# FFN blocks: down product split into high and low passes, some transposes moved later, and the last chunk's copy, update and store cut into halves

A Trainium2 kernel in raw Bass, reviewed for correctness before it was run.

## The reference

~~~python
import numpy as np
import jax
import jax.numpy as jnp
def _softmax(x, axis=-1):
    return jax.nn.softmax(x, axis=axis)
def _gelu(x):
    return jax.nn.gelu(x, approximate=True)
def _silu(x):
    return jax.nn.silu(x)
def _sigmoid(x):
    return jax.nn.sigmoid(x)
def _layernorm(x, axis=-1, eps=1e-05):
    m = jnp.mean(x, axis=axis, keepdims=True)
    v = jnp.var(x, axis=axis, keepdims=True)
    return (x - m) / jnp.sqrt(v + eps)
def _scatter_add(tgt, idx, src, axis=0):
    return tgt.at[idx].add(src)
def _segment_sum(src, seg, n):
    return jax.ops.segment_sum(src, seg, n)
kernel_name = 'mk_macaron_d1_jaxref_r8_170949'
def setup_inputs(seed: int=0):
    np.random.seed(seed)
    _w = jnp.asarray
    def _L0_attn_setup():
        import jax, jax.numpy as jnp
        import numpy as np
        DIM = 256
        HEADS = 16
        HEAD_DIM = DIM // HEADS
        RANK = 16
        ALPHA = 8.0
        SCALING = ALPHA / RANK
        SCALE = HEAD_DIM ** (-0.5)
        def lora_linear(x, W, b, Bm, Am):
            out = jnp.einsum('bld,od->blo', x, W) + b
            upd = jnp.einsum('blr,or->blo', jnp.einsum('bld,rd->blr', x, Bm), Am)
            return out + SCALING * upd
        def _split(t):
            B, L, D = t.shape
            return t.reshape(B, L, HEADS, HEAD_DIM).transpose(0, 2, 1, 3)
        key = jax.random.key(seed)
        ks = jax.random.split(key, 20)
        B, L = (4, 256)
        x = jax.random.normal(ks[0], (B, L, DIM), dtype=jnp.float32)
        s = 0.02
        inp = {'x': x}
        for i, name in enumerate(['q', 'k', 'v', 'o']):
            inp[f'W{name}'] = jax.random.normal(ks[1 + 4 * i], (DIM, DIM), jnp.float32) * s
            inp[f'b{name}'] = jax.random.normal(ks[2 + 4 * i], (DIM,), jnp.float32) * s
            inp[f'B{name}'] = jax.random.normal(ks[3 + 4 * i], (RANK, DIM), jnp.float32) * s
            inp[f'A{name}'] = jax.random.uniform(ks[4 + 4 * i], (DIM, RANK), jnp.float32, -0.1, 0.1)
        return inp
    _L0_attn_in = _L0_attn_setup()
    def _L0_ffn_setup():
        import jax, jax.numpy as jnp
        import numpy as np
        HIDDEN = 256
        INTER = 1024
        RETRIEVAL = 128
        NUM_EXPERTS = 512
        NUM_KEYS = 64
        TOP_K = 8
        B, S = (4, 256)
        key = jax.random.key(seed)
        ks = jax.random.split(key, 8)
        sc = 0.02
        return {'hidden_states': jax.random.normal(ks[0], (B, S, HIDDEN), jnp.float32), 'W_q': jax.random.normal(ks[1], (HIDDEN, RETRIEVAL), jnp.float32) * sc, 'keys': jax.random.normal(ks[2], (2, RETRIEVAL // 2, NUM_KEYS), jnp.float32) * sc, 'down_embed': jax.random.normal(ks[3], (NUM_EXPERTS, HIDDEN), jnp.float32) * sc, 'up_embed': jax.random.normal(ks[4], (NUM_EXPERTS, HIDDEN), jnp.float32) * sc, 'gate_w': jax.random.normal(ks[5], (HIDDEN, INTER), jnp.float32) * sc, 'up_w': jax.random.normal(ks[6], (HIDDEN, INTER), jnp.float32) * sc, 'down_w': jax.random.normal(ks[7], (INTER, HIDDEN), jnp.float32) * sc}
    _L0_ffn_in = _L0_ffn_setup()
    _d = {'L0_attn_x': _L0_attn_in['x'], 'L0_attn_Wq': _L0_attn_in['Wq'], 'L0_attn_bq': _L0_attn_in['bq'], 'L0_attn_Bq': _L0_attn_in['Bq'], 'L0_attn_Aq': _L0_attn_in['Aq'], 'L0_attn_Wk': _L0_attn_in['Wk'], 'L0_attn_bk': _L0_attn_in['bk'], 'L0_attn_Bk': _L0_attn_in['Bk'], 'L0_attn_Ak': _L0_attn_in['Ak'], 'L0_attn_Wv': _L0_attn_in['Wv'], 'L0_attn_bv': _L0_attn_in['bv'], 'L0_attn_Bv': _L0_attn_in['Bv'], 'L0_attn_Av': _L0_attn_in['Av'], 'L0_attn_Wo': _L0_attn_in['Wo'], 'L0_attn_bo': _L0_attn_in['bo'], 'L0_attn_Bo': _L0_attn_in['Bo'], 'L0_attn_Ao': _L0_attn_in['Ao'], 'L0_ffn_W_q': _L0_ffn_in['W_q'], 'L0_ffn_keys': _L0_ffn_in['keys'], 'L0_ffn_down_embed': _L0_ffn_in['down_embed'], 'L0_ffn_up_embed': _L0_ffn_in['up_embed'], 'L0_ffn_gate_w': _L0_ffn_in['gate_w'], 'L0_ffn_up_w': _L0_ffn_in['up_w'], 'L0_ffn_down_w': _L0_ffn_in['down_w']}
    _x0 = _d['L0_attn_x']
    _d['L0_attn_x'] = jax.random.normal(jax.random.fold_in(jax.random.key(seed), 1), (2, 1024, 256), dtype=_x0.dtype)
    del _x0
    return _d
def reference(L0_attn_x, L0_attn_Wq, L0_attn_bq, L0_attn_Bq, L0_attn_Aq, L0_attn_Wk, L0_attn_bk, L0_attn_Bk, L0_attn_Ak, L0_attn_Wv, L0_attn_bv, L0_attn_Bv, L0_attn_Av, L0_attn_Wo, L0_attn_bo, L0_attn_Bo, L0_attn_Ao, L0_ffn_W_q, L0_ffn_keys, L0_ffn_down_embed, L0_ffn_up_embed, L0_ffn_gate_w, L0_ffn_up_w, L0_ffn_down_w):
    def _L0_attn_ref(x, Wq, bq, Bq, Aq, Wk, bk, Bk, Ak, Wv, bv, Bv, Av, Wo, bo, Bo, Ao):
        import jax, jax.numpy as jnp
        import numpy as np
        DIM = 256
        HEADS = 16
        HEAD_DIM = DIM // HEADS
        RANK = 16
        ALPHA = 8.0
        SCALING = ALPHA / RANK
        SCALE = HEAD_DIM ** (-0.5)
        def lora_linear(x, W, b, Bm, Am):
            out = jnp.einsum('bld,od->blo', x, W) + b
            upd = jnp.einsum('blr,or->blo', jnp.einsum('bld,rd->blr', x, Bm), Am)
            return out + SCALING * upd
        def _split(t):
            B, L, D = t.shape
            return t.reshape(B, L, HEADS, HEAD_DIM).transpose(0, 2, 1, 3)
        q = _split(lora_linear(x, Wq, bq, Bq, Aq))
        k = _split(lora_linear(x, Wk, bk, Bk, Ak))
        v = _split(lora_linear(x, Wv, bv, Bv, Av))
        scores = jnp.einsum('bhqd,bhkd->bhqk', q, k) * SCALE
        attn = jax.nn.softmax(scores, axis=-1)
        out = jnp.einsum('bhqk,bhkd->bhqd', attn, v)
        B, H, L, hd = out.shape
        out = out.transpose(0, 2, 1, 3).reshape(B, L, H * hd)
        return lora_linear(out, Wo, bo, Bo, Ao)
    def _L0_ffn_ref(hidden_states, W_q, keys, down_embed, up_embed, gate_w, up_w, down_w):
        import jax, jax.numpy as jnp
        import numpy as np
        HIDDEN = 256
        INTER = 1024
        RETRIEVAL = 128
        NUM_EXPERTS = 512
        NUM_KEYS = 64
        TOP_K = 8
        B, S = (4, 256)
        b, s, h = hidden_states.shape
        n = b * s
        queries = (hidden_states @ W_q).reshape(2, n, RETRIEVAL // 2)
        routing = jnp.einsum('tnd,tdk->tnk', queries, keys)
        scores2, idx2 = jax.lax.top_k(routing, TOP_K)
        sx, sy = (scores2[0], scores2[1])
        ix, iy = (idx2[0], idx2[1])
        all_scores = (sx[:, :, None] + sy[:, None, :]).reshape(n, TOP_K * TOP_K)
        all_idx = (ix[:, :, None] * NUM_KEYS + iy[:, None, :]).reshape(n, TOP_K * TOP_K)
        scores, pk = jax.lax.top_k(all_scores, TOP_K)
        indices = jnp.take_along_axis(all_idx, pk, axis=-1)
        de = down_embed[indices]
        ue = up_embed[indices]
        x = hidden_states.reshape(n, h)
        ew = jnp.einsum('nh,nkh->nk', x, de)
        ew = jax.nn.silu(ew) * jax.nn.softmax(scores, axis=-1)
        experts_states = jnp.einsum('nk,nkh->nh', ew, ue).reshape(b, s, h)
        mlp = jax.nn.silu(x @ gate_w) * (x @ up_w) @ down_w
        return mlp.reshape(b, s, h) + experts_states
    x = L0_attn_x
    x = x + 0.5 * _L0_ffn_ref(_layernorm(x, axis=-1), L0_ffn_W_q, L0_ffn_keys, L0_ffn_down_embed, L0_ffn_up_embed, L0_ffn_gate_w, L0_ffn_up_w, L0_ffn_down_w)
    x = x + _L0_attn_ref(_layernorm(x, axis=-1), L0_attn_Wq, L0_attn_bq, L0_attn_Bq, L0_attn_Aq, L0_attn_Wk, L0_attn_bk, L0_attn_Bk, L0_attn_Ak, L0_attn_Wv, L0_attn_bv, L0_attn_Bv, L0_attn_Av, L0_attn_Wo, L0_attn_bo, L0_attn_Bo, L0_attn_Ao)
    x = x + 0.5 * _L0_ffn_ref(_layernorm(x, axis=-1), L0_ffn_W_q, L0_ffn_keys, L0_ffn_down_embed, L0_ffn_up_embed, L0_ffn_gate_w, L0_ffn_up_w, L0_ffn_down_w)
    return x
_drawn_inputs = setup_inputs
def setup_inputs(seed=0):
    import zlib
    import numpy as np
    out = dict(_drawn_inputs(seed))
    spreads = {}
    factors = {'L0_attn_Wq': 8.0,
     'L0_attn_bq': 8.0,
     'L0_attn_Bq': 8.0,
     'L0_attn_Aq': 8.0,
     'L0_attn_Wk': 8.0,
     'L0_attn_bk': 64.0,
     'L0_attn_Bk': 8.0,
     'L0_attn_Ak': 8.0,
     'L0_attn_Wv': 8.0,
     'L0_attn_bv': 8.0,
     'L0_attn_Bv': 8.0,
     'L0_attn_Av': 8.0,
     'L0_attn_Wo': 8.0,
     'L0_attn_bo': 23.312,
     'L0_attn_Bo': 8.0,
     'L0_attn_Ao': 8.0,
     'L0_ffn_W_q': 8.0,
     'L0_ffn_keys': 8.0,
     'L0_ffn_down_embed': 8.0,
     'L0_ffn_up_embed': 8.0}
    for name, (base, spread) in spreads.items():
        noise = np.random.default_rng([zlib.crc32(name.encode()), seed]).standard_normal(out[name].shape)
        drawn = base * np.exp(spread * noise) if base else spread * noise
        out[name] = jnp.asarray(drawn.astype(out[name].dtype))
    for name, factor in factors.items():
        out[name] = (out[name] * factor).astype(out[name].dtype)
    return out
~~~

## The kernel before

This version passed the check below.

Parts that the change does not touch are left out, as marked.

~~~python
from contextlib import ExitStack
import concourse.bass as bass
from concourse import mybir
F32 = mybir.dt.float32
F32R = mybir.dt.float32r
ALU = mybir.AluOpType
ACT = mybir.ActivationFunctionType
AXIS_X = mybir.AxisListType.X
ds = bass.ds
P = 128
BATCH, SEQ, DIM = 2, 1024, 256
TOKENS = BATCH * SEQ
KT = DIM // P
TILES = TOKENS // P
JT = SEQ // P
CHUNK = 512
CHUNKS = TOKENS // CHUNK
CT = CHUNK // P
HEADS, HD, RANK = 16, 16, 16
LORA_SCALE = 8.0 / RANK
SCORE_SCALE = HD ** -0.5
INTER, EXPERTS, KEYS, RETRIEVAL, TOP = 1024, 512, 64, 128, 8
GRID_ROWS = EXPERTS // KEYS
FT = INTER // P
ET = EXPERTS // P
UNITS = FT + ET
EPS = 1e-5
HALF_INTER = INTER // 2
# ... lines 29 to 35 left out
UNITS_ALL = CHUNKS * UNITS
HIDDEN_RING, SPLIT_RING = 3, 3
ROUTE_PAIRS = 2 * CHUNKS
EARLY_PAIRS = JT // 2
PAIR_TILES = 2
# ... lines 41 to 67 left out
def variances_on_vector(v, n, stats, some, batch):
# ... lines 69 to 71 left out
    done = batch * 7
    v.tensor_tensor(work[0], even_mean, odd_mean, ALU.add).then_inc(n.var_done, 1)
    v.tensor_tensor(work[1], even_mean, odd_mean, ALU.subtract).then_inc(n.var_done, 1)
    v.tensor_tensor(work[2], even_m2, odd_m2, ALU.add).then_inc(n.var_done, 1)
    v.wait_ge(n.var_done, done + 3)
    v.tensor_scalar(some(n.mean[:, :]), work[0], 0.5, None, ALU.mult).then_inc(n.var_done, 1)
    v.tensor_tensor(work[3], work[1], work[1], ALU.mult).then_inc(n.var_done, 1)
    v.wait_ge(n.var_done, done + 5)
    v.tensor_scalar(work[0], work[3], 0.25, EPS, ALU.mult, ALU.add).then_inc(n.var_done, 1)
    v.wait_ge(n.var_done, done + 6)
    v.scalar_tensor_tensor(out=some(n.var[:, :]), in0=work[2], scalar=1.0 / DIM, in1=work[0],
                           op0=ALU.mult, op1=ALU.add).then_inc(n.var_done, 1)
def deviations_on_gpsimd(pool, n, minus_half, some, batch):
    pool.wait_ge(n.var_done, (batch + 1) * 7)
    pool.tensor_tensor(some(n.rstd[:, :]), some(n.var[:, :]), some(minus_half), ALU.pow).then_inc(n.rstd_done, 1)
def normalize_on_vector(v, n, x_sb, q, tiles, batch):
    v.wait_ge(n.rstd_done, batch + 1)
    if q >= 2:
        v.wait_ge(n.turned, q - 1)
    for i, t in enumerate(tiles):
        v.tensor_scalar(n.xn[:, q % 2, i, :], x_sb[:, t, :], n.mean[:, t:t + 1], n.rstd[:, t:t + 1],
                        ALU.subtract, ALU.mult).then_inc(n.xn_done, 1)
def turn_on_tensor(pe, n, q, bank, ident):
    pe.wait_ge(n.xn_done, (q + 1) * PAIR_TILES)
    for k in range(KT):
        for i in range(PAIR_TILES):
            at = (k * PAIR_TILES + i) * P
            turned = pe.transpose(bank[:, at:at + P], n.xn[:, q % 2, i, k * P:(k + 1) * P], ident)
    turned.then_inc(n.turned, 1)
def by_halves(bank):
    return bank.rearrange("p (k i s) -> p k i s", k=KT, i=PAIR_TILES)
def by_features(bank):
    return bank.rearrange("p (k s) -> p k s", k=KT)
class FfnWeights:
    PARTS = ("gate", "up")
    PIECES = ("gate0", "up0", "late0", "gate1", "up1") + tuple(f"late{i}" for i in range(1, JT))
    ON_VECTOR = "up0"
    AGAIN = ("gate0", "gate1", "up0", "up1") + tuple(f"late{i}" for i in range(JT))
    def __init__(self, sem, blocks):
# ... lines 111 to 118 left out
        self.again_hi, self.again_lo = sem("again_hi"), sem("again_lo")
    def late_hi(self, i):
        return self.late[0][i // (JT // 2)][:, i % (JT // 2), :]
    def late_lo(self, i):
        return self.late[1][i // (JT // 2)][:, i % (JT // 2), :]
    def stand(self, early, middle, late):
# ... lines 125 to 183 left out
class RawProjections:
    def __init__(self, nc, scope, sem, space):
# ... lines 186 to 192 left out
        self.hi = {p: scope.enter_context(nc.sbuf_tensor(f"w{p}_hi", [P, KT, DIM], F32R)) for p in "qkv"}
        self.lo = {p: scope.enter_context(nc.sbuf_tensor(f"w{p}_lo", [P, KT, DIM], F32R)) for p in "qkv"}
# ... lines 195 to 203 left out
    def update_on_tensor(self, pe, i, bank):
# ... lines 205 to 207 left out
        for k in range(KT):
            update = pe.matmul(bank[:, k * DIM:(k + 1) * DIM], self.lora_b[p][:, k * P:(k + 1) * P], self.lora_a[p],
                               start=True, stop=True)
        update.then_inc(self.update_ready, 1)
    def sum_on_vector(self, v, i, bank):
        p = "qkv"[i]
        v.wait_ge(self.update_ready, i + 1)
        v.scalar_tensor_tensor(out=self.whole[p], in0=by_features(bank), scalar=LORA_SCALE,
                               in1=self.whole[p], op0=ALU.mult, op1=ALU.add).then_inc(self.whole_done, 1)
    def round_on_scalar(self, act, i):
        p = "qkv"[i]
# ... lines 219 to 227 left out
class OutputProjection:
    def __init__(self, nc, sem):
        with ExitStack() as scope:
            def sb(name, shape):
                return scope.enter_context(nc.sbuf_tensor(name, shape, F32))
# ... lines 233 to 263 left out
class FfnSpace:
    def __init__(self, nc, sem_of, name):
        with ExitStack() as scope:
            def sb(n, shape, dt=F32):
                return scope.enter_context(nc.sbuf_tensor(f"{name}_{n}", shape, dt))
            def psum(n):
                return scope.enter_context(nc.psum_tensor(f"{name}_{n}", [P, 2, CHUNK], F32))
# ... lines 271 to 305 left out
class LastMix:
    def __init__(self, sem, mixed, turned, inverse, mixed_out, group_out, attn_out):
        self.mixed, self.rows, self.inverse, self.attn_out = mixed, turned, inverse, attn_out
        self.mixed_out, self.group_out = mixed_out, group_out
        self.turned, self.copied, self.inverted = sem("last_turned"), sem("last_copied"), sem("last_inverted")
    def turn_on_tensor(self, pe, bank, ident):
        pe.wait_ge(self.mixed_out, GROUPS)
        for qt in range(JT // 2):
            turn = pe.transpose(bank[:, qt * P:(qt + 1) * P], self.mixed[:, qt * P:(qt + 1) * P], ident)
        turn.then_inc(self.turned, 1)
    def copy_on_scalar(self, act, bank):
        act.wait_ge(self.turned, 1)
        act.wait_ge(self.group_out, 2 * (GROUPS - 2))
        act.activation(self.rows.rearrange("p t a b -> p (t a b)"), bank, ACT.Copy).then_inc(self.copied, 1)
    def write_on_vector(self, v):
# ... lines 321 to 323 left out
        for j in range(2):
            at = (SLOTS - 1) * 2 * HD + j * HD
            v.tensor_tensor(
# ... lines 327 to 329 left out
                .broadcast_to([P, 2, JT // 2, HD]),
                ALU.mult).then_inc(self.group_out, 1)
def ffn_block(block, sem_of, dram, keep, weights, layer, norm, space, raw=None, proj=None, project=None, last=None):
    first = layer == 0
    x_sb, ident = keep["x"], keep["ident"]
    name = f"ffn{layer}"
    DOWN_LAG = 2
    SCORE_STEPS, SCALE_STEPS = 11, 3
    PIECES = weights.PIECES
# ... lines 339 to 345 left out
    total, inverse, row_exp, inside, outside, ones = s.total, s.inverse, s.row_exp, s.inside, s.outside, s.ones
    gate_ps, up_ps, mix_ps, out_ps = s.gate_ps, s.up_ps, s.mix_ps, s.out_ps
    full_done, rows_done, rows_out = s.full_done, s.rows_done, s.rows_out
    if first:
        wq_rows = hidden[0:RETRIEVAL // 2, 0, :].rearrange("p (h x) -> p h x", h=2)
        keys_sb = hidden[0:RETRIEVAL // 2, 1, 0:2 * KEYS].rearrange("p (t k) -> p t k", t=2)
        wq_in, keys_in = sem("wq_in"), sem("keys_in")
        x_in = [sem(f"x_in{i}") for i in range(CHUNKS)]
        ident_zero, folded, fold_out = sem("ident_zero"), sem("folded"), sem("fold_out")
    weights.stand([sums[:, i, :, :, :].rearrange("p h a b -> p (h a b)") for i in range(2)],
                  [mix[:, i, :, :].rearrange("p h e -> p (h e)") for i in range(2)],
                  [out_rows[:, i, :] for i in range(2)])
    ones_set = sem("ones_set")
    scored, route_exp, scaled, grid_done = sem("scored"), sem("route_exp"), sem("scaled"), sem("grid_done")
    blended, clip_done, mix_turned = sem("blended"), sem("clip_done"), sem("mix_turned")
    gate_ready, up_ready = sem("gate_ready"), sem("up_ready")
    tanh_done, gated_done, hidden_done = sem("tanh_done"), sem("gated_done"), sem("hidden_done")
    hidden_hi_done, hidden_lo_done = sem("hidden_hi_done"), sem("hidden_lo_done")
    down_done = sem("down_done")
    out_copied, out_turned, x_updated, stored = sem("out_copied"), sem("out_turned"), sem("x_updated"), sem("stored")
    def tiles_of(j):
        return j, JT + j
    if first:
        ROUTE_AT = [[max(c * UNITS - 4, 0) + i for i in range(8)] for c in range(CHUNKS)]
    else:
        ROUTE_AT = [[3, 4, 4, 5, 5, 6, 6, 7], [12, 13, 14, 15, 16, 17, 18, 18]]
        ROUTE_AT += [[c * UNITS - 4 + i for i in range(8)] for c in (2, 3)]
    def routing_beside(u):
        return [(c, i) for c in range(CHUNKS) for i, at in enumerate(ROUTE_AT[c]) if at == u]
    PAIR_AT = (1, 8, 15, 27)
    def pair_beside(u, later):
        return PAIR_AT.index(u - later) if not first and u - later in PAIR_AT else None
    def pair_bank(p, second):
        return (up_ps if p == 1 else mix_ps)[:, second, :]
    def pair_tiles(a, p):
        return a[:, JT + 2 * p:JT + 2 * p + 2]
# ... lines 382 to 391 left out
    TURN_AT = {0: 4, 1: 5, 8: 6, 9: 7} if first else {}
    ROWS_AT = {3: 4, 4: 5, 10: 6, 11: 7} if first else {}
    HI_AT = {0: 4, 1: 5, 8: 6, 9: 7} if first else {}
    ROUTES_AT = {4: 4, 5: 5, 11: 6, 12: 7} if first else {}
    LO_AT = {0: 4, 1: 5, 9: 6, 10: 7} if first else {}
    XN_AT = {2: 6, 3: 7} if first else {}
    SPLIT_AT = {0: 4, 1: 5, 2: 6, 3: 7, 4: 8, 5: 9, 6: 10, 7: 11}
    POST_TURN, POST_HI, POST_LO, POST_VAR, POST_RSTD, POST_XN = 8, 8, 9, 3, 4, 6
    LORA_AT = 3 * UNITS + 5
# ... lines 401 to 406 left out
    def _(sp):
        if first:
# ... lines 409 to 412 left out
            def load_x(c):
                sp.dma_start(x_sb[:, c * CT:(c + 1) * CT, :], x_tiles[:, c * CT:(c + 1) * CT, :]
                             ).then_inc(x_in[c], 16)
            load_x(0)
            load_x(2)
            for piece in PIECES[:6]:
                weights.load(sp, dram, piece)
            load_x(1)
            load_x(3)
            raw.load(sp, dram)
            for piece in PIECES[6:]:
                weights.load(sp, dram, piece)
            proj.load_biases(sp, dram)
        else:
            out_tiles = dram["out"].rearrange("(t p) d -> p t d", p=P)
            for c in range(CHUNKS):
                sp.wait_ge(x_updated, (c + 1) * CT)
                sp.dma_start(out_tiles[:, c * CT:(c + 1) * CT, :], x_sb[:, c * CT:(c + 1) * CT, :]
                             ).then_inc(stored, 16)
            sp.wait_ge(stored, CHUNKS * 16)
    @block.tensor
    def _(pe):
        def turn(q):
            if 2 <= q < 6:
                pe.wait_ge(n.lo_done, q - 1)
            elif q >= 6:
                u = next(u for u in range(UNITS_ALL) if TURN_AT.get(u) == q or post_step(u, POST_TURN) == q)
                pe.wait_ge(hidden_done, u - 1)
            turn_on_tensor(pe, n, q, turn_bank(q), ident[:, :])
        def rows_product(j):
            pe.wait_ge(full_done, j + 1)
            if 2 <= j < EARLY_PAIRS:
                pe.wait_ge(rows_out, j - 1)
            if j >= EARLY_PAIRS:
                pe.wait_ge(n.lo_done, j + 1)
            routing_rows(pe, s, j, rows_bank(j), lambda i, k: keep["route_w"][:, k, i, :, :]
                         .rearrange("p h k -> p (h k)"))
        def turn_attention(p):
            if p == 0:
                pe.wait_ge(last.group_out, 2 * GROUPS)
# ... lines 453 to 455 left out
            else:
                pe.wait_ge(x_updated, (p - 1) * CT)
            project.turn_on_tensor(pe, JT // 2 + p, pair_bank(p, 0), last.attn_out, ident[:, :]
                                   ).then_inc(project.turned, 1)
        def output_product(p):
            pe.wait_ge(project.columns_done, p + 1)
# ... lines 462 to 496 left out
        def mix_bank_free(u):
# ... lines 498 to 506 left out
            else:
                pe.wait_ge(x_updated, c * CT)
                if first and c == CHUNKS - 1:
                    pe.wait_ge(raw.whole_done, 3)
# ... lines 511 to 529 left out
        def up(u):
# ... lines 531 to 536 left out
            product3(pe, up_ps[:, u % 2, :], up_weight(m), n.tokens(c)).then_inc(up_ready, 1)
        def turn_mix(u):
            e = u % UNITS - FT
            mix_bank_free(u)
            for jh in range(4):
                turned = pe.transpose(mix_ps[:, e % 2, jh * P:(jh + 1) * P],
                                      mix[:, jh // 2, jh % 2, e * P:(e + 1) * P], ident[:, :])
            turned.then_inc(mix_turned, 1)
        def down(u):
            c, m = divmod(u, UNITS)
            piece = (m if m < FT else m - FT + 12) // 2
            if first and c == 0 and m % 2 == 0:
                weights.wait_split(pe, f"late{piece}")
            if not first and c == 0 and m % 2 == 0:
                weights.wait_again(pe, f"late{piece}")
            if u == 0:
                pe.wait_ge(rows_out, EARLY_PAIRS)
                if not first:
                    pe.wait_ge(last.copied, 1)
            pe.wait_ge(hidden_lo_done, u + 1)
            for k in range(KT):
                at = slice(m % 2 * DIM + k * P, m % 2 * DIM + (k + 1) * P)
                w_hi, w_lo = weights.late_hi(piece)[:, at], weights.late_lo(piece)[:, at]
                x_hi, x_lo = hidden_hi[:, u % SPLIT_RING, :], hidden_lo[:, u % SPLIT_RING, :]
                pe.matmul(out_ps[:, k, :], w_hi, x_hi, start=(m == 0), stop=False)
                pe.matmul(out_ps[:, k, :], w_lo, x_hi, start=False, stop=False)
                out = pe.matmul(out_ps[:, k, :], w_hi, x_lo, start=False, stop=(m == UNITS - 1))
            out.then_inc(down_done, 1)
        def turn_out(c):
            pe.wait_ge(out_copied, (c + 1) * KT)
            pe.wait_ge(hidden_done, (c + 1) * UNITS)
            for tt in range(CT):
                for k in range(KT):
                    at = tt % 2 * DIM + k * P
                    turned = pe.transpose(mix_ps[:, tt // 2, at:at + P], out_rows[:, k, tt * P:(tt + 1) * P],
                                          ident[:, :])
            turned.then_inc(out_turned, 1)
        pe.wait_ge(keep["ident_done"], 2)
        if first:
            pe.wait_ge(wq_in, 16)
            pe.wait_ge(keys_in, 16)
            fold_ps = gate_ps[:, 0, :].rearrange("p (k t h y) -> p k t h y", k=KT, t=2, h=2)
            for half in range(2):
                for k in range(KT):
                    for t in range(2):
                        fold = pe.matmul(fold_ps[:, k, t, half, :], wq_rows[:, half, k * P:(k + 1) * P],
                                         keys_sb[:, t, :], start=True, stop=True)
            fold.then_inc(folded, 1)
            pe.wait_ge(fold_out, 1)
            turn(0)
            for j in range(1, EARLY_PAIRS):
                turn(j)
                rows_product(j - 1)
            rows_product(EARLY_PAIRS - 1)
        for u in range(UNITS_ALL):
            gate(u)
            if u == 0 and not first:
                pe.wait_ge(rows_out, JT // 2 - 1)
                last.turn_on_tensor(pe, out_ps[:, 0, :], ident[:, :])
            if pair_beside(u, 0) is not None:
                turn_attention(pair_beside(u, 0))
            if pair_beside(u, 2) is not None:
                turn_pair(pair_beside(u, 2))
            if u % UNITS < FT:
                up(u)
            else:
                turn_mix(u)
            if u in TURN_AT:
                turn(TURN_AT[u])
            if post_step(u, POST_TURN) is not None:
                turn(post_step(u, POST_TURN))
            if u in ROWS_AT:
                rows_product(ROWS_AT[u])
            if first and LORA_AT <= u < LORA_AT + 3:
                i = u - LORA_AT
                if i == 0:
                    pe.wait_ge(x_updated, 3 * CT)
                if i == 2:
                    pe.wait_ge(raw.whole_done, 1)
                raw.update_on_tensor(pe, i, mix_ps[:, i % 2, :])
            if u >= DOWN_LAG:
                if u % UNITS == DOWN_LAG and u > UNITS:
                    turn_out(u // UNITS - 1)
                down(u - DOWN_LAG)
            if pair_beside(u, 0) is not None:
                output_product(pair_beside(u, 0))
            if pair_beside(u, 2) is not None:
                pair_rows(pair_beside(u, 2))
        if first:
            for m in range(2):
                if m == 0:
                    pe.wait_ge(hidden_done, (CHUNKS - 1) * UNITS + FT)
                    pe.wait_ge(n.lo_done, JT + 2 * (CHUNKS - 1))
                proj.product_on_tensor(pe, m, up_ps[:, m, :])
        for u in range(UNITS_ALL - DOWN_LAG, UNITS_ALL):
            down(u)
        if first:
            pe.wait_ge(gated_done, UNITS_ALL)
            for m in range(2, PROJECTED):
                proj.product_on_tensor(pe, m, gate_ps[:, m - 2, :])
        turn_out(CHUNKS - 1)
    @block.scalar
    def _(act):
        def high_parts(q):
            act.wait_ge(n.turned, q + 1)
            if q < JT:
                if q >= 2:
# ... lines 644 to 656 left out
        def attention_columns(p):
            act.wait_ge(project.turned, p + 1)
            act.activation(project.columns_of(JT // 2 + p), pair_bank(p, 0), ACT.Copy
                           ).then_inc(project.columns_done, 1)
        def route_exps(c, jp):
            act.wait_ge(scored, (2 * c + jp + 1) * SCORE_STEPS)
            act.activation(expo[:, jp, :, :, :], expo[:, jp, :, :, :], ACT.Exp).then_inc(route_exp, 1)
            act.activation(top_exp[:, jp, :, :], top_exp[:, jp, :, :], ACT.Exp).then_inc(route_exp, 1)
        def gate_tanh(u):
            act.wait_ge(gate_ready, u + 1)
            if u >= 2:
                act.wait_ge(gated_done, u - 1)
            act.activation(tanh[:, u % 2, :], gate_ps[:, u % 2, :], ACT.Tanh, scale=0.5).then_inc(tanh_done, 1)
        def round_hidden(u):
            act.wait_ge(hidden_done, u + 1)
            if u >= SPLIT_RING:
                act.wait_ge(down_done, u - SPLIT_RING + 1)
            act.activation(hidden_hi[:, u % SPLIT_RING, :], hidden[:, u % HIDDEN_RING, :], ACT.Copy
                           ).then_inc(hidden_hi_done, 1)
        def copy_out(c):
            act.wait_ge(down_done, (c + 1) * UNITS)
            if c:
                act.wait_ge(out_turned, c)
            for k in range(KT):
                act.activation(out_rows[:, k, :], out_ps[:, k, :], ACT.Copy).then_inc(out_copied, 1)
        if first:
            act.wait_ge(folded, 1)
            act.activation(keep["route_w"][:, :, :, :, :].rearrange("p k t h y -> p (k t h y)"), gate_ps[:, 0, :],
                           ACT.Copy).then_inc(fold_out, 1)
            high_parts(0)
            weights.round_on_scalar(act, PIECES[0])
            for j in range(1, EARLY_PAIRS):
                high_parts(j)
                weights.round_on_scalar(act, PIECES[j])
                routes_out(j - 1)
            routes_out(EARLY_PAIRS - 1)
        for u in range(UNITS_ALL):
            if u == 1 and not first:
                act.wait_ge(weights.again_lo, len(weights.AGAIN))
            gate_tanh(u)
            if u == 0 and not first:
                last.copy_on_scalar(act, out_ps[:, 0, :])
            for c, i in routing_beside(u - 1):
# ... lines 700 to 783 left out
    def _(v):
        stats = keep["stats"]
        def statistics(t):
            v.bn_stats(stats[:, t, :], x_sb[:, t, :]).then_inc(keep["stats_done"], 1)
        def low_parts(q):
            v.wait_ge(n.hi_done, q + 1)
# ... lines 790 to 799 left out
        def add_pair(p):
            t = JT + 2 * p
            pair = x_sb[:, t:t + 2, :].rearrange("p i d -> p (i d)")
            v.wait_ge(project.out_ready, p + 1)
            v.tensor_tensor(pair, pair_bank(p, 1), pair, ALU.add).then_inc(project.x_done, 1)
            v.wait_ge(project.x_done, JT // 2 + p + 1)
            statistics(t)
            statistics(t + 1)
            v.wait_ge(keep["stats_done"], 2 * TILES + t + 2)
            variances_on_vector(v, n, stats, lambda a: pair_tiles(a, p), 1 + p)
        def r(c, jp):
            return routes[:, 2 * c + jp, :, :, :]
        def pair_sums(c, jp, h):
            v.tensor_tensor(sums[:, jp, h, :, :],
                            r(c, jp)[:, 0, h, 0:GRID_ROWS].unsqueeze(2).broadcast_to([P, GRID_ROWS, KEYS]),
                            r(c, jp)[:, 1, h, :].unsqueeze(1).broadcast_to([P, GRID_ROWS, KEYS]),
                            ALU.add).then_inc(scored, 1)
        def score_keys(c, jp):
            j = 2 * c + jp
# ... lines 819 to 826 left out
            v.tensor_tensor(pairs[:, jp, :, :, :],
                            best[:, jp, 0, :, :].unsqueeze(3).broadcast_to([P, 2, TOP, TOP]),
                            best[:, jp, 1, :, :].unsqueeze(2).broadcast_to([P, 2, TOP, TOP]),
                            ALU.add).then_inc(scored, 1)
            v.tensor_tensor(expo[:, jp, :, :, :].rearrange("p b h k -> p (b h) k"),
                            r(c, jp).rearrange("p b h k -> p (b h) k"),
# ... lines 833 to 843 left out
        def scale(c, jp):
# ... lines 845 to 850 left out
            v.tensor_tensor(row_exp[:, jp, :, :], expo[:, jp, 0, :, 0:GRID_ROWS],
                            inverse[:, jp, :].unsqueeze(2).broadcast_to([P, 2, GRID_ROWS]),
                            ALU.mult).then_inc(scaled, 1)
        def blend(c, jp):
            j = 2 * c + jp
# ... lines 856 to 863 left out
        ROUTING = (lambda c: score_keys(c, 0), lambda c: score_pairs(c, 0), lambda c: score_keys(c, 1),
                   lambda c: score_pairs(c, 1), lambda c: scale(c, 0), lambda c: scale(c, 1),
                   lambda c: blend(c, 0), lambda c: blend(c, 1))
        def low_part(u):
            v.wait_ge(hidden_hi_done, u + 1)
            if u >= SPLIT_RING:
                v.wait_ge(down_done, u - SPLIT_RING + 1)
            v.tensor_tensor(hidden_lo[:, u % SPLIT_RING, :], hidden[:, u % HIDDEN_RING, :],
                            hidden_hi[:, u % SPLIT_RING, :].bitcast(F32), ALU.subtract
                            ).then_inc(hidden_lo_done, 1)
        def unit(u):
# ... lines 875 to 878 left out
            v.scalar_tensor_tensor(out=gated[:, :], in0=tanh[:, u % 2, :], scalar=1.0,
                                   in1=gate_ps[:, u % 2, :], op0=ALU.add, op1=ALU.mult).then_inc(gated_done, 1)
            v.wait_ge(gated_done, u + 1)
            if u >= HIDDEN_RING:
                v.wait_ge(hidden_lo_done, u - HIDDEN_RING + 1)
            if m < FT:
                v.wait_ge(up_ready, c * FT + m + 1)
                v.tensor_tensor(hidden[:, u % HIDDEN_RING, :], gated[:, :], up_ps[:, u % 2, :],
                                ALU.mult).then_inc(hidden_done, 1)
                return
            e = m - FT
            v.wait_ge(mix_turned, c * ET + e + 1)
            v.tensor_tensor(hidden[:, u % HIDDEN_RING, :].rearrange("p (j i h) -> p j i h", j=2, h=2),
                            gated[:, :].rearrange("p (j i h) -> p j i h", j=2, h=2),
                            mix_ps[:, e % 2, :].rearrange("p (j h i) -> p j i h", j=2, h=2),
                            ALU.mult).then_inc(hidden_done, 1)
        def update(c):
            v.wait_ge(out_turned, c + 1)
            for tt in range(CT):
                v.scalar_tensor_tensor(out=x_sb[:, c * CT + tt, :],
                                       in0=mix_ps[:, tt // 2, tt % 2 * DIM:(tt % 2 + 1) * DIM], scalar=0.25,
                                       in1=x_sb[:, c * CT + tt, :], op0=ALU.mult, op1=ALU.add
                                       ).then_inc(x_updated, 1)
            if first:
                for tt in range(CT):
                    v.wait_ge(x_updated, c * CT + tt + 1)
                    statistics(c * CT + tt)
        if first:
            def look(c):
                v.wait_ge(x_in[c], 16)
                for t in range(c * CT, (c + 1) * CT):
                    statistics(t)
            look(0)
# ... lines 912 to 917 left out
            for j in range(EARLY_PAIRS):
# ... lines 919 to 925 left out
                if j + 2 < EARLY_PAIRS:
                    normalize(j + 2)
            v.wait_ge(keep["stats_done"], counted + TILES // 2)
            variances_on_vector(v, n, stats, lambda a: tiles_across(a, 1), 1)
            normalize(EARLY_PAIRS)
            normalize(EARLY_PAIRS + 1)
        else:
            last.write_on_vector(v)
            v.wait_ge(keep["x_biased"], CHUNKS)
        for u in range(UNITS_ALL):
            unit(u)
# ... lines 937 to 944 left out
            if first and u >= UNITS and u % UNITS == POST_VAR:
                c = u // UNITS - 1
                v.wait_ge(keep["stats_done"], TILES + (c + 1) * CT)
                variances_on_vector(v, n, stats, lambda a, c=c: tiles_along(a, c), 2 + c)
            if post_step(u, POST_XN) is not None:
                normalize(post_step(u, POST_XN))
            if pair_beside(u, 1) is not None:
                normalize(JT // 2 + pair_beside(u, 1))
            if pair_beside(u, 2) is not None:
                low_parts(JT // 2 + pair_beside(u, 2))
            for c, i in routing_beside(u):
                ROUTING[i](c)
            if first and LORA_AT <= u < LORA_AT + 3:
                raw.sum_on_vector(v, u - LORA_AT, mix_ps[:, (u - LORA_AT) % 2, :])
            if u % UNITS == DOWN_LAG and u > UNITS:
                update(u // UNITS - 1)
            if pair_beside(u, 0) is not None:
                add_pair(pair_beside(u, 0))
        low_part(UNITS_ALL - 1)
        if first:
            for m in range(PROJECTED):
                proj.low_on_vector(v, m, (up_ps, gate_ps)[m // 2][:, m % 2, :])
        update(CHUNKS - 1)
SLOTS = 4
GROUPS = SLOTS * KT * BATCH
HALF = SEQ // 2
STACK_ROWS = 3 * HD
SHIFT_ROW = STACK_ROWS
TILE_ROWS = 64
STACK_DMAS = 12
LAST = CHUNKS - 1
QK = 2 * KT * CHUNKS
PROJECTED = 4
def batch_of(g):
    return g // (GROUPS // BATCH)
def features_of(g):
    return g // SLOTS % KT
def space_of(g):
    return features_of(g) * BATCH + batch_of(g)
class Projections:
# ... lines 985 to 1004 left out
    def product_on_tensor(self, pe, m, bank):
# ... lines 1006 to 1008 left out
        pe.wait_ge(self.norm.lo_done, JT + 2 * (c + 1))
        product3(pe, bank, self.raw.split(p, slice(f * P, (f + 1) * P)), self.norm.tokens(c)).then_inc(self.ready, 1)
    def round_on_scalar(self, act, m, bank):
        p, f, _ = self.what(m)
# ... lines 1013 to 1016 left out
    def low_on_vector(self, v, m, bank):
# ... lines 1018 to 1022 left out
        v.scalar_tensor_tensor(out=lo, in0=bank, scalar=self.bias[p][:, f:f + 1], in1=hi.bitcast(F32),
                               op0=ALU.add, op1=ALU.subtract).then_inc(self.lo_done, 1)
    def value_rows_on_tensor(self, pe, t, bank):
        at = slice(t % CT * P, (t % CT + 1) * P)
# ... lines 1027 to 1055 left out
def attention_block(nc, block, sem, dram, keep, attn, proj, norm, halves, weights, project, later, later_space):
    KEY_TILES = SEQ // P
    STRIP = 32
    PAIRS = 2 * KEY_TILES
    SCORES = KEY_TILES * 2 * 2
    EARLY = 6
    RING, PROBS = 3, 2
    OUT_TURN_AT, MAX_TURN_AT = 2, 6
    COPY_AFTER = 3
    UPDATE_AT, TURN_ROWS_AT, PRODUCT_AT = 5, 3, 5
    FIRST_PAIR_AT = 9
    NORM_PAIRS = JT // 2
    LATER_TURNS, LATER_ROWS = (1, 2, 3, 4), (3, 4, 5, 6)
# ... lines 1069 to 1084 left out
    PLACE = {what: at for at, what in enumerate(ring_order())}
# ... lines 1086 to 1093 left out
    with ExitStack() as scope:
        def sb(n, shape, dt):
            return scope.enter_context(nc.sbuf_tensor(n, shape, dt))
        def psum(n, shape, dt):
            return scope.enter_context(nc.psum_tensor(n, shape, dt))
# ... lines 1099 to 1131 left out
        FRONT = [("product", m) for m in range(10)] + [("turn", 0), ("turn", 1), ("product", 10), ("product", 11)]
# ... lines 1133 to 1148 left out
        def _(sp):
# ... lines 1150 to 1169 left out
            load_maxima(0)
            sp.wait_ge(proj.rows_done, TILES)
            for s in (2, 3):
                stacks[s].load(sp, proj, s)
# ... lines 1174 to 1183 left out
        def _(pool):
# ... lines 1185 to 1207 left out
            def write_out(g):
# ... lines 1209 to 1213 left out
                for j in range(2):
                    at = s * 2 * HD + j * HD
                    pool.tensor_tensor(
# ... lines 1217 to 1219 left out
                        .broadcast_to([P, 2, KEY_TILES // 2, HD]),
                        ALU.mult).then_inc(group_out, 1)
            for g in range(SLOTS):
                load_values(g)
# ... lines 1224 to 1228 left out
            def add_update():
                pool.wait_ge(project.raw_in, 48)
                pool.wait_ge(ring_out, PLACE["update", 0] + 1)
                pool.tensor_tensor(project.w[:, :, :].rearrange("p k o -> p (k o)"),
                                   project.w[:, :, :].rearrange("p k o -> p (k o)"), project.rows[:, 0, :], ALU.add
                                   ).then_inc(project.whole_done, 1)
            def add_pair(r):
                pair = keep["x"][:, 2 * r:2 * r + 2, :].rearrange("p i d -> p (i d)")
                pool.wait_ge(x_biased, CHUNKS)
                pool.wait_ge(ring_out, PLACE["product", r] + 1)
                pool.tensor_tensor(pair, pair, project.rows[:, (r + 1) % 2, :], ALU.add).then_inc(project.x_done, 1)
            for g in range(GROUPS - 1):
                write_out(g)
# ... lines 1242 to 1256 left out
        def _(pe):
# ... lines 1258 to 1270 left out
            def ring_slot(n):
                if n >= RING:
                    pe.wait_ge(ring_out, n - RING + 1)
                else:
                    pe.wait_ge(proj.rows_out, TILES // 2 - RING - 1 + n + 1)
                return score_ps[:, n % RING, :]
            def turn_group_max(g):
# ... lines 1278 to 1346 left out
            def value_rows(t):
                r = t // 2
                if t % 2 == 0 and r < 2:
                    pe.wait_ge(norm.lo_done, JT + 2 * LAST + r + 1)
                elif t % 2 == 0:
                    pe.wait_ge(proj.lo_done, 9 + r)
# ... lines 1353 to 1370 left out
            for m in range(EARLY):
                max_scores(1, m)
                value_rows(10 + m)
                if m == 1:
                    turn_group_max(0)
            pe.wait_ge(proj.rows_out, TILES // 2)
            for g in range(GROUPS):
                for kt in range(KEY_TILES):
# ... lines 1379 to 1407 left out
        def _(act):
# ... lines 1409 to 1439 left out
            def high_parts(q):
                act.wait_ge(norm.turned, JT + 2 * LAST + q + 1)
                act.activation(norm.along(norm.xhi, LAST * CT + 2 * q), by_features(front_bank("turn", q)), ACT.Copy
                               ).then_inc(norm.hi_done, 1)
# ... lines 1444 to 1486 left out
        def _(v):
# ... lines 1488 to 1501 left out
            def last_rows(q):
                t = LAST * CT + 2 * q
                normalize_on_vector(v, norm, keep["x"], JT + 2 * LAST + q, (t, t + 1), 2 + LAST)
            v.wait_ge(keep["stats_done"], 2 * TILES)
            variances_on_vector(v, norm, keep["stats"], lambda a: tiles_along(a, LAST), 2 + LAST)
            low_part(4)
# ... lines 1508 to 1512 left out
            for q in range(2):
                t = LAST * CT + 2 * q
                v.wait_ge(norm.hi_done, JT + 2 * LAST + q + 1)
                v.tensor_tensor(norm.along(norm.xlo, t), by_features(front_bank("turn", q)),
                                norm.along(norm.xhi, t).bitcast(F32), ALU.subtract).then_inc(norm.lo_done, 1)
# ... lines 1518 to 1529 left out
            for t in range(JT):
                v.wait_ge(project.x_done, t // 2 + 1)
                v.bn_stats(keep["stats"][:, t, :], keep["x"][:, t, :]).then_inc(keep["stats_done"], 1)
            v.wait_ge(keep["stats_done"], 2 * TILES + JT)
            variances_on_vector(v, later, keep["stats"], lambda a: a[:, 0:JT], 0)
            for q in range(2):
                normalize_on_vector(v, later, keep["x"], q, (2 * q, 2 * q + 1), 0)
            for q in range(NORM_PAIRS):
                bank = mix_ps[:, q % 2, :]
                v.wait_ge(later.turned, q + 1)
                v.tensor_copy(later.along(later.xhi, 2 * q), by_features(bank)).then_inc(later.hi_done, 1)
                if q >= 2:
# ... lines 1542 to 1552 left out
def macaron(nc, dram):
    with ExitStack() as outer:
        def sb(name, shape, dt):
            return outer.enter_context(nc.sbuf_tensor(name, shape, dt))
        def sem(name):
            return outer.enter_context(nc.semaphore(name))
# ... lines 1559 to 1585 left out
def kernel(L0_attn_x, L0_attn_Wq, L0_attn_bq, L0_attn_Bq, L0_attn_Aq, L0_attn_Wk, L0_attn_bk, L0_attn_Bk,
# ... lines 1587 to 1607 left out
    for name, a in laid.items():
        arrays[f"in_{name}"] = a = np.ascontiguousarray(a)
        dram[name] = nc.dram_tensor(f"in_{name}", a.shape, mybir.dt.from_np(a.dtype), kind="ExternalInput").ap()
    dram["out"] = nc.dram_tensor("out", (TOKENS, DIM), F32, kind="ExternalOutput").ap()
# ... lines 1612 to 1615 left out
~~~

## The change

The down product should start its high-part matmuls as soon as ScalarE has rounded the hidden tile, and wait for VectorE's low part only before the remaining two matmuls. The transposes of unit 8's mix and of attention pairs 2 and 3 move behind work that is ready earlier. At the end of the second FFN, the last chunk is drained in parallel: ScalarE copies one feature half and VectorE the other. TensorE signals after each pair of token tiles, VectorE updates a whole pair at a time, and two smaller stores replace the last one.

~~~diff
--- before.py
+++ after.py
@@ -361,8 +361,10 @@
     gate_ready, up_ready = sem("gate_ready"), sem("up_ready")
     tanh_done, gated_done, hidden_done = sem("tanh_done"), sem("gated_done"), sem("hidden_done")
     hidden_hi_done, hidden_lo_done = sem("hidden_hi_done"), sem("hidden_lo_done")
     down_done = sem("down_done")
+    if not first:
+        last_down, last_copied = sem("last_down"), sem("last_copied")
     out_copied, out_turned, x_updated, stored = sem("out_copied"), sem("out_turned"), sem("x_updated"), sem("stored")
     def tiles_of(j):
         return j, JT + j
     if first:
@@ -424,13 +426,13 @@
                 weights.load(sp, dram, piece)
             proj.load_biases(sp, dram)
         else:
             out_tiles = dram["out"].rearrange("(t p) d -> p t d", p=P)
-            for c in range(CHUNKS):
-                sp.wait_ge(x_updated, (c + 1) * CT)
-                sp.dma_start(out_tiles[:, c * CT:(c + 1) * CT, :], x_sb[:, c * CT:(c + 1) * CT, :]
-                             ).then_inc(stored, 16)
-            sp.wait_ge(stored, CHUNKS * 16)
+            bounds = [c * CT for c in range(CHUNKS)] + [TILES - CT // 2, TILES]
+            for a, b in zip(bounds, bounds[1:]):
+                sp.wait_ge(x_updated, b)
+                sp.dma_start(out_tiles[:, a:b, :], x_sb[:, a:b, :]).then_inc(stored, 16)
+            sp.wait_ge(stored, (CHUNKS + 1) * 16)
     @block.tensor
     def _(pe):
         def turn(q):
             if 2 <= q < 6:
@@ -552,26 +554,37 @@
             if u == 0:
                 pe.wait_ge(rows_out, EARLY_PAIRS)
                 if not first:
                     pe.wait_ge(last.copied, 1)
+            x_hi, x_lo = hidden_hi[:, u % SPLIT_RING, :], hidden_lo[:, u % SPLIT_RING, :]
+            features = [slice(m % 2 * DIM + k * P, m % 2 * DIM + (k + 1) * P) for k in range(KT)]
+            pe.wait_ge(hidden_hi_done, u + 1)
+            for k, at in enumerate(features):
+                pe.matmul(out_ps[:, k, :], weights.late_hi(piece)[:, at], x_hi, start=(m == 0), stop=False)
+                pe.matmul(out_ps[:, k, :], weights.late_lo(piece)[:, at], x_hi, start=False, stop=False)
             pe.wait_ge(hidden_lo_done, u + 1)
-            for k in range(KT):
-                at = slice(m % 2 * DIM + k * P, m % 2 * DIM + (k + 1) * P)
-                w_hi, w_lo = weights.late_hi(piece)[:, at], weights.late_lo(piece)[:, at]
-                x_hi, x_lo = hidden_hi[:, u % SPLIT_RING, :], hidden_lo[:, u % SPLIT_RING, :]
-                pe.matmul(out_ps[:, k, :], w_hi, x_hi, start=(m == 0), stop=False)
-                pe.matmul(out_ps[:, k, :], w_lo, x_hi, start=False, stop=False)
-                out = pe.matmul(out_ps[:, k, :], w_hi, x_lo, start=False, stop=(m == UNITS - 1))
-            out.then_inc(down_done, 1)
+            for k, at in enumerate(features):
+                out = pe.matmul(out_ps[:, k, :], weights.late_hi(piece)[:, at], x_lo, start=False,
+                                stop=(m == UNITS - 1))
+                if not first and u == UNITS_ALL - 1:
+                    out.then_inc(last_down, 1)
+            if not (not first and u == UNITS_ALL - 1):
+                out.then_inc(down_done, 1)
         def turn_out(c):
-            pe.wait_ge(out_copied, (c + 1) * KT)
+            end = not first and c == CHUNKS - 1
+            if end:
+                pe.wait_ge(out_copied, c * KT + 1)
+                pe.wait_ge(last_copied, 1)
+            else:
+                pe.wait_ge(out_copied, (c + 1) * KT)
             pe.wait_ge(hidden_done, (c + 1) * UNITS)
             for tt in range(CT):
                 for k in range(KT):
                     at = tt % 2 * DIM + k * P
                     turned = pe.transpose(mix_ps[:, tt // 2, at:at + P], out_rows[:, k, tt * P:(tt + 1) * P],
                                           ident[:, :])
-            turned.then_inc(out_turned, 1)
+                if tt == CT - 1 or end and tt == CT // 2 - 1:
+                    turned.then_inc(out_turned, 1)
         pe.wait_ge(keep["ident_done"], 2)
         if first:
             pe.wait_ge(wq_in, 16)
             pe.wait_ge(keys_in, 16)
@@ -592,16 +605,18 @@
             gate(u)
             if u == 0 and not first:
                 pe.wait_ge(rows_out, JT // 2 - 1)
                 last.turn_on_tensor(pe, out_ps[:, 0, :], ident[:, :])
-            if pair_beside(u, 0) is not None:
+            if pair_beside(u, 0) in (0, 1):
                 turn_attention(pair_beside(u, 0))
             if pair_beside(u, 2) is not None:
                 turn_pair(pair_beside(u, 2))
             if u % UNITS < FT:
                 up(u)
-            else:
+            elif u != FT:
                 turn_mix(u)
+            if pair_beside(u, 0) in (2, 3):
+                turn_attention(pair_beside(u, 0))
             if u in TURN_AT:
                 turn(TURN_AT[u])
             if post_step(u, POST_TURN) is not None:
                 turn(post_step(u, POST_TURN))
@@ -617,8 +632,10 @@
             if u >= DOWN_LAG:
                 if u % UNITS == DOWN_LAG and u > UNITS:
                     turn_out(u // UNITS - 1)
                 down(u - DOWN_LAG)
+            if u == FT:
+                turn_mix(u)
             if pair_beside(u, 0) is not None:
                 output_product(pair_beside(u, 0))
             if pair_beside(u, 2) is not None:
                 pair_rows(pair_beside(u, 2))
@@ -673,12 +690,16 @@
                 act.wait_ge(down_done, u - SPLIT_RING + 1)
             act.activation(hidden_hi[:, u % SPLIT_RING, :], hidden[:, u % HIDDEN_RING, :], ACT.Copy
                            ).then_inc(hidden_hi_done, 1)
         def copy_out(c):
-            act.wait_ge(down_done, (c + 1) * UNITS)
+            end = not first and c == CHUNKS - 1
+            if end:
+                act.wait_ge(last_down, 1)
+            else:
+                act.wait_ge(down_done, (c + 1) * UNITS)
             if c:
                 act.wait_ge(out_turned, c)
-            for k in range(KT):
+            for k in range(1 if end else KT):
                 act.activation(out_rows[:, k, :], out_ps[:, k, :], ACT.Copy).then_inc(out_copied, 1)
         if first:
             act.wait_ge(folded, 1)
             act.activation(keep["route_w"][:, :, :, :, :].rearrange("p k t h y -> p (k t h y)"), gate_ps[:, 0, :],
@@ -891,8 +912,18 @@
             v.tensor_tensor(hidden[:, u % HIDDEN_RING, :].rearrange("p (j i h) -> p j i h", j=2, h=2),
                             gated[:, :].rearrange("p (j i h) -> p j i h", j=2, h=2),
                             mix_ps[:, e % 2, :].rearrange("p (j h i) -> p j i h", j=2, h=2),
                             ALU.mult).then_inc(hidden_done, 1)
+        def copy_last():
+            v.wait_ge(last_down, 2)
+            v.wait_ge(out_turned, CHUNKS - 1)
+            v.tensor_copy(out_rows[:, 1, :], out_ps[:, 1, :]).then_inc(last_copied, 1)
+        def update_last():
+            for i in range(2):
+                pair = x_sb[:, LAST * CT + 2 * i:LAST * CT + 2 * i + 2, :].rearrange("p t d -> p (t d)")
+                v.wait_ge(out_turned, CHUNKS + i)
+                v.scalar_tensor_tensor(out=pair, in0=mix_ps[:, i, :], scalar=0.25, in1=pair, op0=ALU.mult, op1=ALU.add
+                                       ).then_inc(x_updated, 2)
         def update(c):
             v.wait_ge(out_turned, c + 1)
             for tt in range(CT):
                 v.scalar_tensor_tensor(out=x_sb[:, c * CT + tt, :],
@@ -963,9 +994,12 @@
         low_part(UNITS_ALL - 1)
         if first:
             for m in range(PROJECTED):
                 proj.low_on_vector(v, m, (up_ps, gate_ps)[m // 2][:, m % 2, :])
-        update(CHUNKS - 1)
+            update(CHUNKS - 1)
+        else:
+            copy_last()
+            update_last()
 SLOTS = 4
 GROUPS = SLOTS * KT * BATCH
 HALF = SEQ // 2
 STACK_ROWS = 3 * HD
~~~

## The check

The check is the build for the chip, then a run in the instruction-level simulator with its race detector on. The run must end, and the outputs must be finite and agree with the reference within bounds. The ways it can end:

A. it passes
B. a data race: two accesses to the same memory (SBUF, PSUM or DRAM) that nothing orders, a PSUM bank conflict among them
C. a semaphore race: a wait that different increments can meet, or an increment or clear that is not ordered with a wait and can change what the wait sees
D. deadlock or hang: instructions wait on each other for ever, whether the build finds the cycle, the simulator stops, or the run times out
E. NaN or inf turns up in an output or on the way
F. wrong values: finite, but they differ from the reference by more than the check allows
G. a read of memory that was never written or still holds another tile's data, or an access out of bounds
H. the build refuses the kernel: no space, an operand or instruction that the hardware rules do not allow, or a check of the builder such as low-precision accumulation
I. the chip stops the program with an error

## The review, before the run

Constants: `UNITS` = 12, `UNITS_ALL` = 48, `FT` = 8, `CT` = 4, `KT` = 2, `CHUNKS` = 4.

**Down product.**
- The first two matmuls per `k` read only `hidden_hi` and the late weights, and now follow `pe.wait_ge(hidden_hi_done, u + 1)`. `hidden_lo` is read only after `pe.wait_ge(hidden_lo_done, u + 1)`.
- The ring is safe. `round_hidden` and `low_part` reuse a slot after `down_done` reaches `u - SPLIT_RING + 1`, and that increment still sits on the last low matmul.
- `out_ps` is restarted at m = 0 only after `turn_out(c - 1)` waited for `out_copied`. At u = 0 the `rows_out` and `last.copied` waits still come first.
- Banks k = 0 and k = 1 are separate, each starts once per chunk, and `stop` stays on the final matmul. Only the summation order changes.
- The late weights keep `wait_split` and `wait_again` ahead of the first matmul. Their bodies are not shown; they must cover the low weights without help from `hidden_lo_done`.

**Deferred `turn_mix(8)`, both layers.**
- It now follows `down(6)`, while VectorE's `unit(8)` waits for `mix_turned`. A cycle through `hidden_lo_done` would need `low_part(6)` to come after `unit(8)`.
- Only `low_part(47)` is left after the loop, so the loop's lag is one unit and `low_part(6)` belongs to trip 7. No cycle.
- In layer 0, `turn(6)` now precedes it. Its wait `hidden_done >= 7` matches `up_ps[:, 0]` being freed by unit 6, so it should not share a `mix_ps` bank.
- In layer 1, pair 1 lives in `up_ps` by `pair_bank`, which units 8 to 11 do not use.
- `mix_turned` still rises in unit order.

**Attention pairs 2 and 3 (u = 15, 27).** The wait for `x_updated` 4 or 8 is met by `update(0)` or `update(1)` on VectorE trips 14 and 26. `up(u)` needs only older units. The bank, `mix_ps[:, 0]`, is not touched by `up`.

**The tail of layer 1.**
- `last_down` gets 1 after bank 0's last matmul and 2 after bank 1's. ScalarE waits for 1 and reads bank 0; VectorE waits for 2 and reads bank 1. TensorE may still write bank 1 during ScalarE's read. The Trainium skill's PSUM page allows that, because collisions are per bank and quadrant.
- Unit 47 no longer raises `down_done`. The remaining visible ring waits need at most 45, and `copy_out(3)` uses `last_down`.
- `out_copied` ends at 6 + 1 = 7, which is `c * KT + 1`. VectorE's half has its own semaphore, so no counter has two writers.
- Both writers of `out_rows` wait for `out_turned >= 3`, so `turn_out(2)` has finished reading.
- `out_turned` goes 3, 4, 5. `update_last` waits for 4 and then 5. Tiles 0 and 1 fill `mix_ps` bank 0; tiles 2 and 3 fill bank 1. VectorE reads bank 0 while TensorE writes bank 1.
- `hidden_done >= 48` frees both `mix_ps` banks before the transposes.
- Shapes: `mix_ps[:, i, :]` and the flattened pair are both [128, 512], in the same tile order. There is one PSUM input and one SBUF input.
- `x_updated` reaches 12, 14, 16. `bounds` is 0, 4, 8, 12, 14, 16: five stores, and `stored` waits for 80.
- `tensor_copy` stays fp32 to fp32, so it loses nothing. `LAST` is a module global equal to 3.
- `last_down` and `last_copied` exist only for layer 1, and only layer 1 paths use them. `LastMix` also names a semaphore `last_copied`, but the repeated per-layer names imply that `sem` adds a prefix.

**Least trust.** `.then_inc(x_updated, 2)` is the only visible compute increment other than 1. The Trainium skill's overview says compute semaphores step by 1. This reads as a contrast with the DMA's 16 rather than a refusal of other amounts, and every wait value is reached exactly. The hidden bank and weight helpers come next.

Chances: A 86%, B 3%, C 2%, D 3%, E 0.5%, F 1.5%, G 1%, H 2.5%, I 0.5%.
Forecast: A.

## The result

The version passed the check. It also gave the right result on a Trainium2 chip.

## Which parts matter

Each of these was run through the same check:

- the change without its part at lines 621 to 680 (from `if pair_beside(u, 0) is not None:`) of the kernel before: failed with a data race ("RaceCondition: Single-core race (core 0) / READ(ffn0_mix) without proper synchronization with prior op WRITE(ffn0_mix) which is DVE instruction #107, but this READ is only synchronized with DVE instructions through #106. / Prior Instruction I-2084 : DVE TensorScalarPtr wait:S[ffn0_scored]>=22 out=[dt.float32@ffn0_mix_set+1024:[[2048, 128], [1, 512]], dt.float32@ffn0_inside_set+2:[[4, 128], [1, 1]]] in=[dt.float32@ffn0_sums_set+1024:[[2048, 128], [1, 512]], dt.float32@ffn0_top_set+23:[[32, 128], [1, 1]], dt.float32@ffn0_mix_set+1024:[[2048, 128], [1, 512]")
- the change without its part at lines 895 to 967 (from `def update(c):`) of the kernel before: deadlocked ("DeadlockException: Deadlock detected! / simulate(): machine quiescent with 9 timeline(s) still parked — deadlock: /   core 0 I-11199: parked on SemWait { wait: SyncWait { sync_type: semaphore, id: 233, ant_name: Some("ffn1_out_turned"), wait_mode: sem_ge_imm, wait_value: Some(4), wait_reg: None }, receive_overhead_ns: 7 }")

## Why

The check passed and the result was right on a Trainium2 chip. Two leave-out runs decide two of the links; the rest is read from the code.

**The moved `turn_mix(8)`.** The loop skips it at `elif u != FT:` and calls it once, after `down(u - DOWN_LAG)`. Without the part at lines 621 to 680, that second call is gone and unit 8's transposes never happen.

That run failed with a race on `ffn0_mix`. The unordered write waits for `S[ffn0_scored]>=22`. As `route_exps` counts, 22 is (2·0 + 1 + 1)·11, chunk 0, second pair; offset 1024 in a row of 2048 is the half `mix[:, 1, ...]`. The first call left that reads `mix` is `turn_mix(9)`. So the move must keep unit 8's call ahead of unit 9's: its waits also cover later reads. Which wait does this stands in the body of `mix_bank_free`, left out above, and the report does not name the reading engine.

The move also closes no cycle. VectorE's `unit(8)` waits for `mix_turned`, and TensorE raises it only after `down(6)`, which needs `low_part(6)`. The pass shows that `low_part(6)` comes before `unit(8)`.

**The last copy.** In `turn_out(3)` of layer 1, TensorE waits for `out_copied` at 7 and then `last_copied` at 1, before any transpose. The only increment of `last_copied` is in `copy_last`.

Without the part at lines 895 to 967, VectorE has no `copy_last` and runs `update(3)` after `low_part(47)`. It waits for `out_turned` at 4, the value in the report. The count stands at 3, since TensorE is held earlier in its own order, at `last_copied`. This is a missing increment rather than a cycle. The report prints one of nine parked timelines; the holder is read from the code.

**Counts at the end.** `down_done` stops at 47 in layer 1, so `copy_out(3)` must use `last_down`. The old wait for 48 would never be met. The first leave-out run also removed that edit, but it stopped earlier, in layer 0, so it does not test this. `out_turned` runs 3, 4, 5; `x_updated` runs 12, 14, 16; five stores give `stored` 80. A store bound that is not a sum of those steps would still wait for the next step (not run).

**Banks at the end.** `last_down` rises once per bank. ScalarE reads bank 0 at 1, VectorE bank 1 at 2. TensorE may still be writing bank 1 while ScalarE reads bank 0; the Trainium skill's page on PSUM places collisions within one bank and quadrant. Had VectorE waited for 1, it could have read bank 1 during the last matmul (not run). `update_last` waits for `CHUNKS + i` and reads bank i, whose four transposes ended before that increment.

**The split down product.** High matmuls wait for `hidden_hi_done`, low ones for `hidden_lo_done`. Each bank starts once per chunk, at m = 0. Within a bank the three matmuls of a unit keep their order (high by high, low weight by high, high by low), so the split changes only how the two banks interleave and leaves the order of summation as it was. `down_done` stays on the last low matmul of every unit but unit 47 of layer 1, after which no slot is reused; this keeps both rings from being overwritten early.

**Attention pairs 2 and 3.** They wait for `x_updated` at 4 and 8, raised on VectorE's trips 14 and 26, before TensorE's trips 15 and 27 need them.

No run isolates the down split, the attention move, the step of 2 or the split store.

## On a chip

The chip run gave the right result, so nothing in the printed result is left open about correctness for that run. The tail lets engines work on neighbouring PSUM banks at the same time; that this stays clear of a collision rests on the bank and quadrant rule named above, and no run here isolates it. Whether the new order saves time is shown by nothing here.

## The review in hindsight

The forecast was right. The deciding work was the tail count: `out_copied` ending at 7, `out_turned` going 3, 4, 5, `x_updated` 12, 14, 16, and "VectorE's half has its own semaphore". The deadlock without `copy_last` confirms that TensorE's wait for `last_copied` needs the increment in `copy_last`. The argument that `low_part(6)` lags by one unit, taken from the lone `low_part(47)` after the loop, also held.

One thing was passed over lightly. The review treated the move of `turn_mix(8)` as a question of cycles and possible bank sharing. It did not ask what else unit 8's call orders. The first leave-out run shows that reads of `mix` depend on it. The body of the wait is left out above, but the visible call `mix_bank_free(u)` at the head of `turn_mix` showed that waits travel with the call. The line "`mix_turned` still rises in unit order" covers the needed order without saying why it matters.

The place given least trust, `.then_inc(x_updated, 2)`, proved harmless. The line "Only the summation order changes" was inexact: within each bank the order of the three matmuls is the same before and after.

## What to carry to other kernels

When a block of instructions moves, list the waits that move with it: later instructions on the same engine may rely on them. A call skipped in one place and made in another needs both edits, and a missing one can show up as a race on data the block only reads. When a final step gets its own semaphore, find every instruction that raises it and every older wait that counted on the increment it replaced.
